# A change to a kernel

A Trainium2 kernel in Tile. Each change is traced through the code before it is run; then its result is given, and at the end why.

## The kernel

This version passes the check below.

~~~python
from contextlib import ExitStack
import concourse.bass as bass
import concourse.tile as tile
from concourse import mybir
from concourse.bass import ds, ts
from concourse.masks import make_identity
from concourse._compat import with_exitstack
F32 = mybir.dt.float32
AF = mybir.ActivationFunctionType
ALU = mybir.AluOpType
PSUM = bass.MemoryType.PSUM
P = 128
TB = 512
OFF = 4
EPS = 1e-5
PP0 = -1e38
@with_exitstack
def tile_rwkv_attn_hadamard_ffn(
    ctx: ExitStack,
    tc: tile.TileContext,
    x: bass.AP,
    vecs: bass.AP,
    wrT: bass.AP,
    wkT: bass.AP,
    wvT: bass.AP,
    woT: bass.AP,
    w1T: bass.AP,
    w2T: bass.AP,
    w3T: bass.AP,
    had: bass.AP,
    out: bass.AP,
    n_batch: int,
):
    nc = tc.nc
    NT, C = x.shape
    F = w1T.shape[1]
    NB = C // P
    NF = F // P
    NTT = TB // P
    n_chunks = NT // TB
    per_batch = n_chunks // n_batch
    const = ctx.enter_context(tc.tile_pool(name="const", bufs=1))
    xpool = ctx.enter_context(tc.tile_pool(name="xpool", bufs=2 * NTT))
    mixp = ctx.enter_context(tc.tile_pool(name="mixp", bufs=6))
    rkvp = ctx.enter_context(tc.tile_pool(name="rkvp", bufs=NB))
    one = ctx.enter_context(tc.tile_pool(name="one", bufs=1))
    hp = ctx.enter_context(tc.tile_pool(name="hp", bufs=2))
    small = ctx.enter_context(tc.tile_pool(name="small", bufs=3))
    ps = ctx.enter_context(tc.tile_pool(name="ps", bufs=4, space=PSUM))
    ps_acc = ctx.enter_context(tc.tile_pool(name="ps_acc", bufs=NTT, space=PSUM))
    def load_x(i):
        tiles = []
        for t in range(NTT):
            xt = xpool.tile([P, C], F32, tag="x", name=f"x_{i}_{t}")
            nc.sync.dma_start(out=xt, in_=x[ds(i * TB + t * P, P), :])
            tiles.append(xt)
        return tiles
    x_next = load_x(0)
    vec = const.tile([P, 5, NB], F32, name="vec")
    nc.sync.dma_start(out=vec, in_=vecs.rearrange("p (v c) -> p v c", v=5))
    def load_square(w, name):
        t = const.tile([P, NB, C], F32, name=name)
        nc.sync.dma_start(out=t, in_=w.rearrange("(b p) h -> p b h", p=P))
        return t
    wr, wk, wv = load_square(wrT, "wr"), load_square(wkT, "wk"), load_square(wvT, "wv")
    had_sb = const.tile([P, P], F32, name="had_sb")
    nc.sync.dma_start(out=had_sb, in_=had)
    w2 = []
    for j in range(NF):
        t = const.tile([P, C], F32, name=f"w2_{j}")
        nc.sync.dma_start(out=t, in_=w2T[ts(j, P), :])
        w2.append(t)
    w1, w3 = [], []
    NG = 4
    FG = F // NG
    for g in range(NG):
        for lst, w, nm in ((w1, w1T, "w1"), (w3, w3T, "w3")):
            t = const.tile([P, NB, FG], F32, name=f"{nm}_{g}")
            nc.sync.dma_start(out=t, in_=w[:, ts(g, FG)].rearrange("(b p) h -> p b h", p=P))
            lst.append(t)
    wo = load_square(woT, "wo")
    ident = const.tile([P, P], F32, name="ident")
    make_identity(nc, ident)
    neg_half = const.tile([P, 1], F32, name="neg_half")
    nc.gpsimd.memset(neg_half, -0.5)
    omm = const.tile([P, 3, NB], F32, name="omm")
    nc.vector.tensor_scalar(omm, vec[:, 0:3, :], -1.0, 1.0, ALU.mult, ALU.add)
    weff = const.tile([P, NB], F32, name="weff")
    nc.scalar.activation(weff, vec[:, 3, :], AF.Exp)
    nc.vector.tensor_scalar(weff, weff, -1.0, None, ALU.mult)
    carry = [const.tile([P, 3], F32, name=f"carry_{h}") for h in range(NB)]
    xnT = one.tile([P, NB, OFF + TB], F32, name="xnT")
    def layernorm(i, t, xt):
        stats = small.tile([P, nc.vector.BN_STATS_DIM], F32, tag="stats", name=f"st_{i}_{t}")
        mv = small.tile([P, nc.vector.BN_AGGR_DIM], F32, tag="mv", name=f"mv_{i}_{t}")
        rstd = small.tile([P, 1], F32, tag="rstd", name=f"rstd_{i}_{t}")
        nc.vector.bn_stats(out=stats, in_=xt)
        nc.vector.bn_aggr(out=mv, in_=stats)
        nc.vector.tensor_scalar(rstd, mv[:, 1:2], EPS, None, ALU.add)
        nc.gpsimd.tensor_tensor(rstd, rstd, neg_half, ALU.pow)
        xn = mixp.tile([P, C], F32, tag="mix", name=f"xn_{i}_{t}")
        nc.vector.tensor_scalar(xn, xt, mv[:, 0:1], rstd, ALU.subtract, ALU.mult)
        return xn
    def transposed(i, t, xn):
        pt = ps.tile([P, NB, P], F32, tag="mm", name=f"pt_{i}_{t}")
        for c in range(NB):
            nc.tensor.transpose(pt[:, c, :], xn[:, ts(c, P)], ident)
        nc.scalar.copy(xnT[:, :, ds(OFF + t * P, P)], pt)
    def token_before(i):
        if i % per_batch == 0:
            nc.vector.memset(xnT[:, :, OFF - 1 : OFF], 0.0)
        else:
            nc.vector.tensor_copy(xnT[:, :, OFF - 1 : OFF], xnT[:, :, OFF + TB - 1 : OFF + TB])
    def mixed(i, kind):
        tiles = []
        for c in range(NB):
            m = mixp.tile([P, TB], F32, tag="mix", name=f"mix_{i}_{kind}_{c}")
            nc.scalar.activation(m, xnT[:, c, OFF - 1 : OFF - 1 + TB], AF.Copy, scale=omm[:, kind, c : c + 1])
            nc.vector.scalar_tensor_tensor(
                m, xnT[:, c, OFF : OFF + TB], vec[:, kind, c : c + 1], m, ALU.mult, ALU.add
            )
            tiles.append(m)
        return tiles
    def projected(i, kind, mix):
        w, tag = ((wr, "r"), (wk, "k"), (wv, "v"))[kind]
        res = []
        for h in range(NB):
            pp = ps.tile([P, TB], F32, tag="mm", name=f"p{tag}_{i}_{h}")
            for c in range(NB):
                nc.tensor.matmul(pp, lhsT=w[:, c, ts(h, P)], rhs=mix[c], start=(c == 0), stop=(c == NB - 1))
            t = rkvp.tile([P, TB], F32, tag=tag, name=f"{tag}_{i}_{h}")
            if kind == 0:
                nc.scalar.activation(t, pp, AF.Sigmoid)
            else:
                nc.scalar.copy(t, pp)
            res.append(t)
        return res
    def wkv(i, h, r, k, v):
        w_h, u_h = weff[:, h : h + 1], vec[:, 4, h : h + 1]
        st = one.tile([P, 3, TB + 1], F32, tag="st", name=f"state_{i}_{h}")
        e = one.tile([P, 3, TB], F32, tag="e", name=f"e_{i}_{h}")
        pp, aa, bb = st[:, 0, :], st[:, 1, :], st[:, 2, :]
        pp0, pp1 = pp[:, 0:TB], pp[:, 1 : TB + 1]
        e1b, e2b, e1 = e[:, 0, :], e[:, 1, :], e[:, 2, :]
        tt, stt, scan = nc.vector.tensor_tensor, nc.vector.scalar_tensor_tensor, nc.vector.tensor_tensor_scan
        nc.vector.tensor_copy(st[:, :, 0:1], carry[h].unsqueeze(2))
        scan(pp1, w_h.to_broadcast([P, TB]), k, pp[:, 0:1], ALU.add, ALU.max)
        tt(e2b, k, pp1, ALU.subtract)
        stt(e1b, pp0, w_h, pp1, ALU.add, ALU.subtract)
        stt(e1, k, u_h, pp0, ALU.add, ALU.max)
        stt(k, k, u_h, e1, ALU.add, ALU.subtract)
        tt(e1, pp0, e1, ALU.subtract)
        nc.scalar.activation(e, e, AF.Exp)
        nc.scalar.activation(k, k, AF.Exp)
        yield
        tt(aa[:, 1 : TB + 1], e2b, v, ALU.mult)
        scan(aa[:, 1 : TB + 1], e1b, aa[:, 1 : TB + 1], aa[:, 0:1], ALU.mult, ALU.add)
        scan(bb[:, 1 : TB + 1], e1b, e2b, bb[:, 0:1], ALU.mult, ALU.add)
        nc.vector.tensor_copy(carry[h].unsqueeze(2), st[:, :, TB : TB + 1])
        tt(v, k, v, ALU.mult)
        yield
        num, den = e1b, e2b
        tt(den, e1, bb[:, 0:TB], ALU.mult)
        tt(den, den, k, ALU.add)
        nc.vector.reciprocal(den, den)
        tt(num, e1, aa[:, 0:TB], ALU.mult)
        tt(num, num, v, ALU.add)
        tt(r, r, num, ALU.mult)
        tt(r, r, den, ALU.mult)
        yield
    def up(i, j):
        g0, jj = j // (NF // NG), j % (NF // NG)
        pg = ps.tile([P, TB], F32, tag="mm", name=f"pg_{i}_{j}")
        pu = ps.tile([P, TB], F32, tag="mm", name=f"pu_{i}_{j}")
        for pt, w in ((pg, w1[g0]), (pu, w3[g0])):
            for c in range(NB):
                nc.tensor.matmul(
                    pt, lhsT=w[:, c, ts(jj, P)], rhs=xnT[:, c, OFF : OFF + TB], start=(c == 0), stop=(c == NB - 1)
                )
        hid = hp.tile([P, TB], F32, tag="hid", name=f"hid_{i}_{j}")
        nc.scalar.activation(hid, pg, AF.Sigmoid)
        nc.vector.tensor_tensor(hid, hid, pg, ALU.mult)
        nc.vector.tensor_tensor(hid, hid, pu, ALU.mult)
        return hid
    def down(j, hid, acc):
        for t in range(NTT):
            nc.tensor.matmul(acc[t], lhsT=hid[:, ts(t, P)], rhs=w2[j], start=(j == 0), stop=False)
    def fold_hadamard():
        cur = list(w2)
        spare = [mixp.tile([P, C], F32, tag="mix", name=f"fold_{s}") for s in range(2)]
        temps = list(spare)
        s = 1
        while s < NF:
            for a in range(NF):
                if a & s:
                    continue
                b = a | s
                d = spare.pop(0)
                nc.vector.tensor_tensor(d, cur[a], cur[b], ALU.subtract)
                nc.vector.tensor_tensor(cur[a], cur[a], cur[b], ALU.add)
                spare.append(cur[b])
                cur[b] = d
            s *= 2
        homes = [t for t in spare if not any(t is m for m in temps)]
        order = sorted(range(NF), key=lambda j: not any(cur[j] is m for m in temps))
        for j in order:
            home = homes.pop(0) if any(cur[j] is m for m in temps) else cur[j]
            pw = ps.tile([P, C], F32, tag="mm", name=f"pw_{j}")
            nc.tensor.matmul(pw, lhsT=had_sb, rhs=cur[j], start=True, stop=True)
            nc.scalar.mul(home, pw, 1.0 / float(F) ** 0.5)
            w2[j] = home
    token_before(0)
    for t in range(NTT):
        transposed(0, t, layernorm(0, t, x_next[t]))
    mix_r = mixed(0, 0)
    for i in range(n_chunks):
        x_cur = x_next
        if i % per_batch == 0:
            for h in range(NB):
                nc.vector.memset(carry[h][:, 0:1], PP0)
                nc.vector.memset(carry[h][:, 1:3], 0.0)
        r = projected(i, 0, mix_r)
        k = projected(i, 1, mixed(i, 1))
        v = projected(i, 2, mixed(i, 2))
        if i == 0:
            fold_hadamard()
        last = i + 1 == n_chunks
        if not last:
            x_next = load_x(i + 1)
        pieces = (None for h in range(NB) for _ in wkv(i, h, r[h], k[h], v[h]))
        acc = [ps_acc.tile([P, C], F32, tag="acc", name=f"acc_{i}_{t}") for t in range(NTT)]
        hid, xn = None, []
        for j in range(NF):
            new = up(i, j)
            next(pieces, None)
            if hid is not None:
                down(j - 1, hid, acc)
            hid = new
            if not last and j >= NF - NTT:
                xn.append(layernorm(i + 1, j - (NF - NTT), x_next[j - (NF - NTT)]))
        for _ in pieces:
            pass
        if not last:
            token_before(i + 1)
            for t in range(NTT):
                transposed(i + 1, t, xn[t])
            mix_r = mixed(i + 1, 0)
        down(NF - 1, hid, acc)
        for t in range(NTT):
            for h in range(NB):
                nc.tensor.matmul(acc[t], lhsT=r[h][:, ts(t, P)], rhs=wo[:, h, :], start=False, stop=(h == NB - 1))
            nc.vector.tensor_tensor(x_cur[t], acc[t], x_cur[t], ALU.add)
            nc.sync.dma_start(out=out[ds(i * TB + t * P, P), :], in_=x_cur[t])
def kernel(**inputs):
    import numpy as np
    import concourse.bacc as bacc
    from concourse.bass_utils import run_bass_kernel_spmd
    a = {n.split("_", 1)[1]: np.asarray(v) for n, v in inputs.items()}
    x = a["attn_x"]
    B, T, C = x.shape
    vecs = np.stack([a["attn_" + n] for n in ("mu_r", "mu_k", "mu_v", "wkv_w", "wkv_u")])
    vecs = vecs.reshape(5, C // P, P).transpose(2, 0, 1).reshape(P, 5 * (C // P))
    had = np.ones((1, 1), np.float32)
    while had.shape[0] < P:
        had = np.block([[had, had], [had, -had]])
    arrays = {
        "x": x.reshape(B * T, C),
        "vecs": vecs,
        "wrT": a["attn_Wr"].T,
        "wkT": a["attn_Wk"].T,
        "wvT": a["attn_Wv"].T,
        "woT": a["attn_Wo"].T,
        "w1T": a["ffn_W1"].T,
        "w2T": a["ffn_W2"].T,
        "w3T": a["ffn_W3"].T,
        "had": had,
    }
    arrays = {n: np.ascontiguousarray(v) for n, v in arrays.items()}
    nc = bacc.Bacc("TRN2", target_bir_lowering=False, num_devices=1)
    args = {
        n: nc.dram_tensor(n, v.shape, mybir.dt.from_np(v.dtype), kind="ExternalInput").ap() for n, v in arrays.items()
    }
    out = nc.dram_tensor("out", (B * T, C), F32, kind="ExternalOutput").ap()
    with tile.TileContext(nc) as tc:
        tile_rwkv_attn_hadamard_ffn(tc, **args, out=out, n_batch=B)
    r = run_bass_kernel_spmd(nc, [arrays], core_ids=[0])
    return r.results[0]["out"].reshape(B, T, C)
~~~

## The check

Each version is built for the chip and then run in the instruction-level simulator with its race detector on. The run must end, and the outputs must be finite and agree with the reference within bounds. A version can fail by a data race, a semaphore race, a deadlock, NaN or inf, wrong values, a read of memory that it has not written, or a refusal by the build. The simulator fills memory that was never written with NaN and refuses most reads of bytes that still belong to an earlier tile. Tile gives a tile its slot at its first write; tiles of one tag take their slots in the order in which the code first writes them, while other ready work may be reordered; a deadlock over slots is found when the kernel is built.

## Change 1, to the kernel above

~~~diff
--- before.py
+++ after.py
@@ -3,22 +3,33 @@
 import concourse.tile as tile
 from concourse import mybir
 from concourse.bass import ds, ts
-from concourse.masks import make_identity
 from concourse._compat import with_exitstack
 F32 = mybir.dt.float32
 AF = mybir.ActivationFunctionType
 ALU = mybir.AluOpType
 PSUM = bass.MemoryType.PSUM
+DRAM = bass.MemoryType.DRAM
 P = 128
-TB = 512
+H = 512
+TB = 2 * H
+TP = TB // P
 OFF = 4
 EPS = 1e-5
 PP0 = -1e38
+class InOrder:
+    def __init__(self, tc, engine):
+        self.tc, self.engine = tc, engine
+    def __getattr__(self, op):
+        issue = getattr(self.engine, op)
+        def ordered(*args, **kwargs):
+            return self.tc.keep_in_program_order(issue(*args, **kwargs))
+        return ordered
 @with_exitstack
 def tile_rwkv_attn_hadamard_ffn(
     ctx: ExitStack,
     tc: tile.TileContext,
     x: bass.AP,
+    xT: bass.AP,
     vecs: bass.AP,
     wrT: bass.AP,
     wkT: bass.AP,
@@ -28,229 +39,326 @@
     w2T: bass.AP,
     w3T: bass.AP,
     had: bass.AP,
-    out: bass.AP,
+    outT: bass.AP,
     n_batch: int,
 ):
     nc = tc.nc
     NT, C = x.shape
     F = w1T.shape[1]
     NB = C // P
+    KH = NB // 2
     NF = F // P
-    NTT = TB // P
-    n_chunks = NT // TB
-    per_batch = n_chunks // n_batch
+    ND = NF + NB
+    n_blocks = NT // TB
+    per_batch = n_blocks // n_batch
+    pe, dve, act, pool, sp = (InOrder(tc, e) for e in (nc.tensor, nc.vector, nc.scalar, nc.gpsimd, nc.sync))
     const = ctx.enter_context(tc.tile_pool(name="const", bufs=1))
-    xpool = ctx.enter_context(tc.tile_pool(name="xpool", bufs=2 * NTT))
-    mixp = ctx.enter_context(tc.tile_pool(name="mixp", bufs=6))
-    rkvp = ctx.enter_context(tc.tile_pool(name="rkvp", bufs=NB))
-    one = ctx.enter_context(tc.tile_pool(name="one", bufs=1))
-    hp = ctx.enter_context(tc.tile_pool(name="hp", bufs=2))
-    small = ctx.enter_context(tc.tile_pool(name="small", bufs=3))
-    ps = ctx.enter_context(tc.tile_pool(name="ps", bufs=4, space=PSUM))
-    ps_acc = ctx.enter_context(tc.tile_pool(name="ps_acc", bufs=NTT, space=PSUM))
-    def load_x(i):
-        tiles = []
-        for t in range(NTT):
-            xt = xpool.tile([P, C], F32, tag="x", name=f"x_{i}_{t}")
-            nc.sync.dma_start(out=xt, in_=x[ds(i * TB + t * P, P), :])
-            tiles.append(xt)
-        return tiles
-    x_next = load_x(0)
+    ring_a = ctx.enter_context(tc.tile_pool(name="ring_a", bufs=3))
+    ring_b = ctx.enter_context(tc.tile_pool(name="ring_b", bufs=2))
+    small = ctx.enter_context(tc.tile_pool(name="small", bufs=2))
+    ps = ctx.enter_context(tc.tile_pool(name="ps", bufs=1, space=PSUM))
+    dram = ctx.enter_context(tc.tile_pool(name="dram", bufs=1, space=DRAM))
+    up_w = dram.tile([NF, P, 7, KH, P], F32, name="up_w")
+    down_w = dram.tile([NB, P, NF, P], F32, name="down_w")
+    stat_d = dram.tile([n_blocks, 2, TB], F32, name="stat_d")
+    hid = const.tile([P, NF, TB], F32, name="hid")
+    xnT = const.tile([P, NB, OFF + TB], F32, name="xnT")
+    tf = const.tile([P, 4, KH, H], F32, name="tf")
+    r_sb, k_sb, v_sb = (const.tile([P, NB, TB], F32, name=n) for n in ("r_sb", "k_sb", "v_sb"))
+    sa, sb = (const.tile([P, OFF + TB], F32, name=n) for n in ("sa", "sb"))
+    e1b, e1 = (const.tile([P, TB], F32, name=n) for n in ("e1b", "e1"))
+    banks = [ps.tile([P, H], F32, name=f"bank{b}") for b in range(8)]
+    turn = [0]
+    def bank():
+        turn[0] += 1
+        return banks[(turn[0] - 1) % 8]
+    x_tok = k_sb.rearrange("p b t -> p (b t)").rearrange("p (t c) -> p t c", c=C)
+    spread = v_sb[:, 0:2, :]
+    stage = [v_sb[:, 2 + s // 2, ts(s % 2, H)] for s in range(4)]
+    mix_of = {1: tf.rearrange("p f k t -> p (f k t)").rearrange("p (b t) -> p b t", t=TB)}
+    mix_of[2], mix_of[0] = hid[:, NF // 2 : NF // 2 + NB, :], hid[:, NF // 2 + NB : NF, :]
     vec = const.tile([P, 5, NB], F32, name="vec")
-    nc.sync.dma_start(out=vec, in_=vecs.rearrange("p (v c) -> p v c", v=5))
-    def load_square(w, name):
-        t = const.tile([P, NB, C], F32, name=name)
-        nc.sync.dma_start(out=t, in_=w.rearrange("(b p) h -> p b h", p=P))
-        return t
-    wr, wk, wv = load_square(wrT, "wr"), load_square(wkT, "wk"), load_square(wvT, "wv")
+    omm = const.tile([P, 3, NB], F32, name="omm")
+    weff = const.tile([P, NB], F32, name="weff")
     had_sb = const.tile([P, P], F32, name="had_sb")
-    nc.sync.dma_start(out=had_sb, in_=had)
-    w2 = []
-    for j in range(NF):
-        t = const.tile([P, C], F32, name=f"w2_{j}")
-        nc.sync.dma_start(out=t, in_=w2T[ts(j, P), :])
-        w2.append(t)
-    w1, w3 = [], []
-    NG = 4
-    FG = F // NG
-    for g in range(NG):
-        for lst, w, nm in ((w1, w1T, "w1"), (w3, w3T, "w3")):
-            t = const.tile([P, NB, FG], F32, name=f"{nm}_{g}")
-            nc.sync.dma_start(out=t, in_=w[:, ts(g, FG)].rearrange("(b p) h -> p b h", p=P))
-            lst.append(t)
-    wo = load_square(woT, "wo")
-    ident = const.tile([P, P], F32, name="ident")
-    make_identity(nc, ident)
-    neg_half = const.tile([P, 1], F32, name="neg_half")
-    nc.gpsimd.memset(neg_half, -0.5)
-    omm = const.tile([P, 3, NB], F32, name="omm")
-    nc.vector.tensor_scalar(omm, vec[:, 0:3, :], -1.0, 1.0, ALU.mult, ALU.add)
-    weff = const.tile([P, NB], F32, name="weff")
-    nc.scalar.activation(weff, vec[:, 3, :], AF.Exp)
-    nc.vector.tensor_scalar(weff, weff, -1.0, None, ALU.mult)
-    carry = [const.tile([P, 3], F32, name=f"carry_{h}") for h in range(NB)]
-    xnT = one.tile([P, NB, OFF + TB], F32, name="xnT")
-    def layernorm(i, t, xt):
-        stats = small.tile([P, nc.vector.BN_STATS_DIM], F32, tag="stats", name=f"st_{i}_{t}")
-        mv = small.tile([P, nc.vector.BN_AGGR_DIM], F32, tag="mv", name=f"mv_{i}_{t}")
-        rstd = small.tile([P, 1], F32, tag="rstd", name=f"rstd_{i}_{t}")
-        nc.vector.bn_stats(out=stats, in_=xt)
-        nc.vector.bn_aggr(out=mv, in_=stats)
-        nc.vector.tensor_scalar(rstd, mv[:, 1:2], EPS, None, ALU.add)
-        nc.gpsimd.tensor_tensor(rstd, rstd, neg_half, ALU.pow)
-        xn = mixp.tile([P, C], F32, tag="mix", name=f"xn_{i}_{t}")
-        nc.vector.tensor_scalar(xn, xt, mv[:, 0:1], rstd, ALU.subtract, ALU.mult)
-        return xn
-    def transposed(i, t, xn):
-        pt = ps.tile([P, NB, P], F32, tag="mm", name=f"pt_{i}_{t}")
-        for c in range(NB):
-            nc.tensor.transpose(pt[:, c, :], xn[:, ts(c, P)], ident)
-        nc.scalar.copy(xnT[:, :, ds(OFF + t * P, P)], pt)
+    neg_half = const.tile([P, TP], F32, name="neg_half")
+    carry = const.tile([P, NB, 3], F32, name="carry")
+    def load_tokens(i):
+        sp.dma_start(out=x_tok, in_=x[ds(i * TB, TB), :].rearrange("(p t) c -> p t c", p=P))
+    def load_channels(i):
+        sp.dma_start(out=xnT[:, :, OFF : OFF + TB], in_=xT[:, ds(i * TB, TB)].rearrange("(b p) t -> p b t", p=P))
+    def statistics(i):
+        st = small.tile([P, TP, nc.vector.BN_STATS_DIM], F32, tag="st", name=f"st_{i}")
+        mv = small.tile([P, TP, nc.vector.BN_AGGR_DIM], F32, tag="mv", name=f"mv_{i}")
+        rs = small.tile([P, 2, TP], F32, tag="rs", name=f"rs_{i}")
+        for t in range(TP):
+            dve.bn_stats(out=st[:, t, :], in_=x_tok[:, t, :])
+        for t in range(TP):
+            dve.bn_aggr(out=mv[:, t, :], in_=st[:, t, :])
+        dve.tensor_scalar(rs[:, 0, :], mv[:, :, 1], EPS, None, ALU.add)
+        pool.tensor_tensor(rs[:, 0, :], rs[:, 0, :], neg_half, ALU.pow)
+        dve.scalar_tensor_tensor(rs[:, 1, :], mv[:, :, 0], -1.0, rs[:, 0, :], ALU.mult, ALU.mult)
+        sp.dma_start(out=stat_d[i].rearrange("s (p t) -> p s t", p=P), in_=rs)
+        sp.dma_start(out=spread, in_=stat_d[i].unsqueeze(0).to_broadcast([P, 2, TB]))
     def token_before(i):
         if i % per_batch == 0:
-            nc.vector.memset(xnT[:, :, OFF - 1 : OFF], 0.0)
+            dve.memset(xnT[:, :, OFF - 1 : OFF], 0.0)
         else:
-            nc.vector.tensor_copy(xnT[:, :, OFF - 1 : OFF], xnT[:, :, OFF + TB - 1 : OFF + TB])
-    def mixed(i, kind):
-        tiles = []
-        for c in range(NB):
-            m = mixp.tile([P, TB], F32, tag="mix", name=f"mix_{i}_{kind}_{c}")
-            nc.scalar.activation(m, xnT[:, c, OFF - 1 : OFF - 1 + TB], AF.Copy, scale=omm[:, kind, c : c + 1])
-            nc.vector.scalar_tensor_tensor(
-                m, xnT[:, c, OFF : OFF + TB], vec[:, kind, c : c + 1], m, ALU.mult, ALU.add
+            dve.tensor_copy(xnT[:, :, OFF - 1 : OFF], xnT[:, :, OFF + TB - 1 : OFF + TB])
+    def normalize():
+        for b in range(NB):
+            eng = dve if b < KH else pool
+            for s, op in ((0, ALU.mult), (1, ALU.add)):
+                xb = xnT[:, b, OFF : OFF + TB]
+                eng.tensor_tensor(xb, xb, spread[:, s, :], op)
+    def mixed(kind):
+        m = mix_of[kind]
+        for b in range(NB):
+            act.activation(m[:, b, :], xnT[:, b, OFF - 1 : OFF - 1 + TB], AF.Copy, scale=omm[:, kind, b : b + 1])
+            dve.scalar_tensor_tensor(
+                m[:, b, :], xnT[:, b, OFF : OFF + TB], vec[:, kind, b : b + 1], m[:, b, :], ALU.mult, ALU.add
             )
-            tiles.append(m)
-        return tiles
-    def projected(i, kind, mix):
-        w, tag = ((wr, "r"), (wk, "k"), (wv, "v"))[kind]
-        res = []
-        for h in range(NB):
-            pp = ps.tile([P, TB], F32, tag="mm", name=f"p{tag}_{i}_{h}")
-            for c in range(NB):
-                nc.tensor.matmul(pp, lhsT=w[:, c, ts(h, P)], rhs=mix[c], start=(c == 0), stop=(c == NB - 1))
-            t = rkvp.tile([P, TB], F32, tag=tag, name=f"{tag}_{i}_{h}")
-            if kind == 0:
-                nc.scalar.activation(t, pp, AF.Sigmoid)
-            else:
-                nc.scalar.copy(t, pp)
-            res.append(t)
-        return res
-    def wkv(i, h, r, k, v):
+    def load_square(i, kind):
+        t = ring_b.tile([P, NB, C], F32, tag="b", name=f"w_{i}_{kind}")
+        sp.dma_start(out=t, in_=(wrT, wkT, wvT)[kind].rearrange("(b p) h -> p b h", p=P))
+        return t
+    def projected(kind, w, h, half):
+        pt = bank()
+        for b in range(NB):
+            pe.matmul(
+                pt, lhsT=w[:, b, ts(h, P)], rhs=mix_of[kind][:, b, ts(half, H)], start=(b == 0), stop=(b == NB - 1)
+            )
+        dst = (r_sb, k_sb, v_sb)[kind][:, h, ts(half, H)]
+        if kind == 0:
+            act.activation(dst, pt, AF.Tanh, scale=0.5)
+        else:
+            act.copy(dst, pt)
+    def wkv(h):
         w_h, u_h = weff[:, h : h + 1], vec[:, 4, h : h + 1]
-        st = one.tile([P, 3, TB + 1], F32, tag="st", name=f"state_{i}_{h}")
-        e = one.tile([P, 3, TB], F32, tag="e", name=f"e_{i}_{h}")
-        pp, aa, bb = st[:, 0, :], st[:, 1, :], st[:, 2, :]
-        pp0, pp1 = pp[:, 0:TB], pp[:, 1 : TB + 1]
-        e1b, e2b, e1 = e[:, 0, :], e[:, 1, :], e[:, 2, :]
-        tt, stt, scan = nc.vector.tensor_tensor, nc.vector.scalar_tensor_tensor, nc.vector.tensor_tensor_scan
-        nc.vector.tensor_copy(st[:, :, 0:1], carry[h].unsqueeze(2))
-        scan(pp1, w_h.to_broadcast([P, TB]), k, pp[:, 0:1], ALU.add, ALU.max)
-        tt(e2b, k, pp1, ALU.subtract)
-        stt(e1b, pp0, w_h, pp1, ALU.add, ALU.subtract)
-        stt(e1, k, u_h, pp0, ALU.add, ALU.max)
+        r, k, v = r_sb[:, h, :], k_sb[:, h, :], v_sb[:, h, :]
+        a0, a1, b0, b1 = sa[:, OFF - 1 : OFF - 1 + TB], sa[:, OFF : OFF + TB], sb[:, OFF - 1 : OFF - 1 + TB], sb[:, OFF : OFF + TB]
+        first_a, first_b, last_a, last_b = a0[:, 0:1], b0[:, 0:1], a1[:, TB - 1 : TB], b1[:, TB - 1 : TB]
+        tt, stt, scan, copy = dve.tensor_tensor, dve.scalar_tensor_tensor, dve.tensor_tensor_scan, dve.tensor_copy
+        cy = [carry[:, h, n : n + 1] for n in range(3)]
+        def exp(t):
+            act.activation(t, t, AF.Exp)
+        copy(first_a, cy[0])
+        scan(a1, w_h.to_broadcast([P, TB]), k, first_a, ALU.add, ALU.max)
+        tt(b1, k, a1, ALU.subtract)
+        yield
+        stt(e1b, a0, w_h, a1, ALU.add, ALU.subtract)
+        stt(e1, k, u_h, a0, ALU.add, ALU.max)
         stt(k, k, u_h, e1, ALU.add, ALU.subtract)
-        tt(e1, pp0, e1, ALU.subtract)
-        nc.scalar.activation(e, e, AF.Exp)
-        nc.scalar.activation(k, k, AF.Exp)
-        yield
-        tt(aa[:, 1 : TB + 1], e2b, v, ALU.mult)
-        scan(aa[:, 1 : TB + 1], e1b, aa[:, 1 : TB + 1], aa[:, 0:1], ALU.mult, ALU.add)
-        scan(bb[:, 1 : TB + 1], e1b, e2b, bb[:, 0:1], ALU.mult, ALU.add)
-        nc.vector.tensor_copy(carry[h].unsqueeze(2), st[:, :, TB : TB + 1])
+        tt(e1, a0, e1, ALU.subtract)
+        copy(cy[0], last_a)
+        yield lambda: exp(b1), lambda: exp(e1b), lambda: exp(k), lambda: exp(e1)
+        copy(first_a, cy[1])
+        tt(a1, b1, v, ALU.mult)
+        scan(a1, e1b, a1, first_a, ALU.mult, ALU.add)
+        copy(cy[1], last_a)
+        yield
+        copy(first_b, cy[2])
+        scan(b1, e1b, b1, first_b, ALU.mult, ALU.add)
+        copy(cy[2], last_b)
         tt(v, k, v, ALU.mult)
         yield
-        num, den = e1b, e2b
-        tt(den, e1, bb[:, 0:TB], ALU.mult)
+        num, den = e1, e1b
+        tt(den, e1, b0, ALU.mult)
         tt(den, den, k, ALU.add)
-        nc.vector.reciprocal(den, den)
-        tt(num, e1, aa[:, 0:TB], ALU.mult)
+        yield
+        for half in range(2):
+            dve.reciprocal(den[:, ts(half, H)], den[:, ts(half, H)])
+            yield
+        tt(num, e1, a0, ALU.mult)
         tt(num, num, v, ALU.add)
-        tt(r, r, num, ALU.mult)
-        tt(r, r, den, ALU.mult)
-        yield
-    def up(i, j):
-        g0, jj = j // (NF // NG), j % (NF // NG)
-        pg = ps.tile([P, TB], F32, tag="mm", name=f"pg_{i}_{j}")
-        pu = ps.tile([P, TB], F32, tag="mm", name=f"pu_{i}_{j}")
-        for pt, w in ((pg, w1[g0]), (pu, w3[g0])):
-            for c in range(NB):
-                nc.tensor.matmul(
-                    pt, lhsT=w[:, c, ts(jj, P)], rhs=xnT[:, c, OFF : OFF + TB], start=(c == 0), stop=(c == NB - 1)
+        yield
+        stt(r, r, 1.0, num, ALU.add, ALU.mult)
+        stt(r, r, 0.5, den, ALU.mult, ALU.mult)
+        yield
+    def half_of(kh, half):
+        return xnT[:, kh * KH : (kh + 1) * KH, OFF + half * H : OFF + (half + 1) * H]
+    b11, b12, b21, b22 = half_of(0, 0), half_of(0, 1), half_of(1, 0), half_of(1, 1)
+    t1, t2, t3, t4 = (tf[:, n] for n in range(4))
+    def token_forms():
+        sub = ALU.subtract
+        pool.tensor_tensor(t1, b12, b11, sub)
+        pool.tensor_tensor(t2, b22, t1, sub)
+        pool.tensor_tensor(t3, b22, b12, sub)
+        pool.tensor_tensor(t4, b21, t2, sub)
+    def load_forms(i, j):
+        t = ring_a.tile([P, 7, KH, P], F32, tag="a", name=f"up_{i}_{j}")
+        if i:
+            sp.dma_start(out=t, in_=up_w[j])
+            return t
+        for n, w, kh in ((0, w1T, 0), (1, w1T, 1), (6, w3T, 0), (3, w3T, 1)):
+            src = w[kh * KH * P : (kh + 1) * KH * P, ts(j, P)]
+            sp.dma_start(out=t[:, n], in_=src.rearrange("(b p) h -> p b h", p=P))
+        sub = ALU.subtract
+        pool.tensor_tensor(t[:, 4], t[:, 6], t[:, 3], ALU.add)
+        pool.tensor_tensor(t[:, 5], t[:, 4], t[:, 0], sub)
+        pool.tensor_tensor(t[:, 2], t[:, 1], t[:, 5], sub)
+        pool.tensor_tensor(t[:, 6], t[:, 0], t[:, 6], sub)
+        return t
+    def up(i, j, w, tail, steps):
+        def product(pt, form, right, start):
+            for b in range(KH):
+                pe.matmul(
+                    pt, lhsT=w[:, form, b, :], rhs=right[:, b, :], start=start and b == 0, stop=b == KH - 1,
+                    skip_group_check=True,
                 )
-        hid = hp.tile([P, TB], F32, tag="hid", name=f"hid_{i}_{j}")
-        nc.scalar.activation(hid, pg, AF.Sigmoid)
-        nc.vector.tensor_tensor(hid, hid, pg, ALU.mult)
-        nc.vector.tensor_tensor(hid, hid, pu, ALU.mult)
-        return hid
-    def down(j, hid, acc):
-        for t in range(NTT):
-            nc.tensor.matmul(acc[t], lhsT=hid[:, ts(t, P)], rhs=w2[j], start=(j == 0), stop=False)
+        h0, h1 = hid[:, j, 0:H], hid[:, j, H:TB]
+        s5 = small.tile([P, H], F32, tag="s5", name=f"s5_{i}_{j}")
+        pa, pf, pb, pc, pd = (bank() for _ in range(5))
+        product(pa, 0, b11, True)
+        act.copy(pb, pa)
+        product(pf, 4, t1, True)
+        act.copy(s5, pf)
+        product(pb, 5, t2, False)
+        act.copy(pc, pb)
+        for f in tail:
+            f()
+        product(pa, 1, b21, False)
+        act.activation(h0, pa, AF.Tanh, scale=0.5)
+        product(pb, 6, t3, False)
+        act.copy(pd, pb)
+        dve.scalar_tensor_tensor(h0, h0, 1.0, pa, ALU.add, ALU.mult)
+        steps()
+        dve.tensor_tensor(pb, pb, s5, ALU.add)
+        product(pc, 2, b22, False)
+        dve.tensor_tensor(pc, pc, s5, ALU.add)
+        product(pd, 3, t4, False)
+        steps()
+        return (
+            lambda: act.activation(h1, pc, AF.Tanh, scale=0.5),
+            lambda: dve.tensor_tensor(h0, h0, pd, ALU.mult),
+            lambda: dve.scalar_tensor_tensor(h1, h1, 1.0, pc, ALU.add, ALU.mult),
+            lambda: dve.tensor_tensor(h1, h1, pb, ALU.mult),
+        )
     def fold_hadamard():
-        cur = list(w2)
-        spare = [mixp.tile([P, C], F32, tag="mix", name=f"fold_{s}") for s in range(2)]
-        temps = list(spare)
-        s = 1
-        while s < NF:
-            for a in range(NF):
-                if a & s:
+        Q = C // 2
+        area = hid[:, 0:5, :].rearrange("p a t -> p (a t)")[:, 0 : (NF + 2) * Q].rearrange("p (s q) -> p s q", q=Q)
+        for q in range(2):
+            sp.dma_start(out=area[:, 0:NF, :], in_=w2T[:, ts(q, Q)].rearrange("(j p) c -> p j c", p=P))
+            cur, spare = list(range(NF)), [NF, NF + 1]
+            s = 1
+            while s < NF:
+                for a in range(NF):
+                    if a & s:
+                        continue
+                    b = a | s
+                    d = spare.pop(0)
+                    xa, xb = area[:, cur[a], :], area[:, cur[b], :]
+                    dve.tensor_tensor(area[:, d, :], xa, xb, ALU.subtract)
+                    dve.tensor_tensor(xa, xa, xb, ALU.add)
+                    spare.append(cur[b])
+                    cur[b] = d
+                s *= 2
+                yield
+            for n in range(NF // 2 + 1):
+                pair = area[:, 2 * n : 2 * n + 2, :].rearrange("p s q -> p (s q)")
+                pt = bank()
+                pe.matmul(pt, lhsT=had_sb, rhs=pair, start=True, stop=True)
+                act.mul(pair, pt, 0.5 / float(F) ** 0.5)
+            for j in range(NF):
+                src = area[:, cur[j], :].rearrange("p (m c) -> p m c", c=P)
+                sp.dma_start(out=down_w[2 * q : 2 * q + 2, :, j, :].rearrange("m p c -> p m c"), in_=src)
+            yield
+    def load_down(i, m):
+        t = ring_b.tile([P, ND, P], F32, tag="b", name=f"dw_{i}_{m}")
+        sp.dma_start(out=t[:, 0:NF, :], in_=down_w[m])
+        sp.dma_start(out=t[:, NF:ND, :], in_=woT[:, ts(m, P)].rearrange("(b p) c -> p b c", p=P))
+        return t
+    def down(i, m, half, w):
+        slot = 2 * (m % 2) + half
+        res = stage[slot]
+        sp.dma_start(out=res, in_=xT[ts(m, P), ds(i * TB + half * H, H)])
+        pt = bank()
+        for n in range(ND):
+            right = hid[:, n, ts(half, H)] if n < NF else r_sb[:, n - NF, ts(half, H)]
+            pe.matmul(pt, lhsT=w[:, n, :], rhs=right, start=(n == 0), stop=(n == ND - 1))
+        dve.tensor_tensor(res, pt, res, ALU.add)
+        sp.dma_start(out=outT[ts(m, P), ds(i * TB + half * H, H)], in_=res)
+    load_tokens(0)
+    load_channels(0)
+    sp.dma_start(out=vec, in_=vecs.rearrange("p (v c) -> p v c", v=5))
+    sp.dma_start(out=had_sb, in_=had)
+    w_next = load_square(0, 1)
+    pool.memset(neg_half, -0.5)
+    statistics(0)
+    dve.tensor_scalar(omm, vec[:, 0:3, :], -1.0, 1.0, ALU.mult, ALU.add)
+    act.activation(weff, vec[:, 3, :], AF.Exp)
+    dve.tensor_scalar(weff, weff, -1.0, None, ALU.mult)
+    token_before(0)
+    normalize()
+    mixed(1)
+    fold = fold_hadamard()
+    for i in range(n_blocks):
+        last = i + 1 == n_blocks
+        if i % per_batch == 0:
+            dve.memset(carry[:, :, 0:1], PP0)
+            dve.memset(carry[:, :, 1:3], 0.0)
+        exps, todo = [], []
+        def recurrence():
+            for h in range(NB):
+                yield from wkv(h)
+        pieces = recurrence()
+        def step():
+            todo.extend(next(pieces, None) or ())
+        def exponentials(n=2):
+            for _ in range(min(n, len(todo))):
+                todo.pop(0)()
+        for kind, after in ((1, 2), (2, 0), (0, None)):
+            w = w_next
+            if after is not None:
+                w_next = load_square(i, after)
+                mixed(after)
+            if kind == 2:
+                token_forms()
+            for n in range(2 * NB):
+                projected(kind, w, n // 2, n % 2)
+                if i == 0 and kind != 1 and n % 2:
+                    next(fold, None)
+                if i and kind == 2 and n in (2, 5):
+                    step()
+                if i and kind == 0 and n in (1, 4, 7):
+                    exponentials()
+                    step()
+        for _ in fold:
+            pass
+        forms = [load_forms(i, 0), load_forms(i, 1)]
+        tail = ()
+        def steps():
+            exponentials()
+            if len(todo) < 3:
+                step()
+        for j in range(NF):
+            if j + 2 < NF:
+                forms.append(load_forms(i, j + 2))
+            if j == NF - 2:
+                w_next = load_down(i, 0)
+            tail = up(i, j, forms[j], tail, steps)
+        for f in tail:
+            f()
+        for _ in range(9 * NB):
+            exponentials(4)
+            step()
+        if not last:
+            load_tokens(i + 1)
+        for m in range(NB):
+            w = w_next
+            w_next = load_down(i, m + 1) if m + 1 < NB else None if last else load_square(i + 1, 1)
+            for half in range(2):
+                down(i, m, half, w)
+                if last:
                     continue
-                b = a | s
-                d = spare.pop(0)
-                nc.vector.tensor_tensor(d, cur[a], cur[b], ALU.subtract)
-                nc.vector.tensor_tensor(cur[a], cur[a], cur[b], ALU.add)
-                spare.append(cur[b])
-                cur[b] = d
-            s *= 2
-        homes = [t for t in spare if not any(t is m for m in temps)]
-        order = sorted(range(NF), key=lambda j: not any(cur[j] is m for m in temps))
-        for j in order:
-            home = homes.pop(0) if any(cur[j] is m for m in temps) else cur[j]
-            pw = ps.tile([P, C], F32, tag="mm", name=f"pw_{j}")
-            nc.tensor.matmul(pw, lhsT=had_sb, rhs=cur[j], start=True, stop=True)
-            nc.scalar.mul(home, pw, 1.0 / float(F) ** 0.5)
-            w2[j] = home
-    token_before(0)
-    for t in range(NTT):
-        transposed(0, t, layernorm(0, t, x_next[t]))
-    mix_r = mixed(0, 0)
-    for i in range(n_chunks):
-        x_cur = x_next
-        if i % per_batch == 0:
-            for h in range(NB):
-                nc.vector.memset(carry[h][:, 0:1], PP0)
-                nc.vector.memset(carry[h][:, 1:3], 0.0)
-        r = projected(i, 0, mix_r)
-        k = projected(i, 1, mixed(i, 1))
-        v = projected(i, 2, mixed(i, 2))
-        if i == 0:
-            fold_hadamard()
-        last = i + 1 == n_chunks
-        if not last:
-            x_next = load_x(i + 1)
-        pieces = (None for h in range(NB) for _ in wkv(i, h, r[h], k[h], v[h]))
-        acc = [ps_acc.tile([P, C], F32, tag="acc", name=f"acc_{i}_{t}") for t in range(NTT)]
-        hid, xn = None, []
-        for j in range(NF):
-            new = up(i, j)
-            next(pieces, None)
-            if hid is not None:
-                down(j - 1, hid, acc)
-            hid = new
-            if not last and j >= NF - NTT:
-                xn.append(layernorm(i + 1, j - (NF - NTT), x_next[j - (NF - NTT)]))
-        for _ in pieces:
-            pass
-        if not last:
-            token_before(i + 1)
-            for t in range(NTT):
-                transposed(i + 1, t, xn[t])
-            mix_r = mixed(i + 1, 0)
-        down(NF - 1, hid, acc)
-        for t in range(NTT):
-            for h in range(NB):
-                nc.tensor.matmul(acc[t], lhsT=r[h][:, ts(t, P)], rhs=wo[:, h, :], start=False, stop=(h == NB - 1))
-            nc.vector.tensor_tensor(x_cur[t], acc[t], x_cur[t], ALU.add)
-            nc.sync.dma_start(out=out[ds(i * TB + t * P, P), :], in_=x_cur[t])
+                if (m, half) == (0, 0):
+                    token_before(i + 1)
+                    load_channels(i + 1)
+                    statistics(i + 1)
+                if (m, half) == (1, 1):
+                    normalize()
+                if (m, half) == (2, 1):
+                    mixed(1)
 def kernel(**inputs):
     import numpy as np
     import concourse.bacc as bacc
@@ -265,6 +373,7 @@
         had = np.block([[had, had], [had, -had]])
     arrays = {
         "x": x.reshape(B * T, C),
+        "xT": x.reshape(B * T, C).T,
         "vecs": vecs,
         "wrT": a["attn_Wr"].T,
         "wkT": a["attn_Wk"].T,
@@ -280,8 +389,8 @@
     args = {
         n: nc.dram_tensor(n, v.shape, mybir.dt.from_np(v.dtype), kind="ExternalInput").ap() for n, v in arrays.items()
     }
-    out = nc.dram_tensor("out", (B * T, C), F32, kind="ExternalOutput").ap()
+    out = nc.dram_tensor("out", (C, B * T), F32, kind="ExternalOutput").ap()
     with tile.TileContext(nc) as tc:
-        tile_rwkv_attn_hadamard_ffn(tc, **args, out=out, n_batch=B)
+        tile_rwkv_attn_hadamard_ffn(tc, **args, outT=out, n_batch=B)
     r = run_bass_kernel_spmd(nc, [arrays], core_ids=[0])
-    return r.results[0]["out"].reshape(B, T, C)
+    return r.results[0]["out"].T.reshape(B, T, C)
~~~

### Trace

1. Hunks in order.
 - Header: `make_identity` goes. `DRAM`, `H = 512`, `TB = 1024`, `TP = 8` and the wrapper `InOrder` come in.
 - Signature: `xT` is a new input and `out` becomes `outT`.
 - Pools and buffers: new rings `ring_a` (3) and `ring_b` (2), eight PSUM tiles `bank0..7`, DRAM tiles `up_w`, `down_w`, `stat_d`, and fixed SBUF tiles `hid`, `xnT`, `tf`, `r_sb`, `k_sb`, `v_sb`, `sa`, `sb`, `e1b`, `e1`, with aliases `x_tok`, `spread`, `stage`, `mix_of`.
 - Layernorm: `statistics` goes through `stat_d`, and `normalize` works in channel layout.
 - Projections: weights are reloaded through tag `b`, and the sigmoid becomes a tanh.
 - `wkv`: in place on `sa`, `sb`, `e1b`, `e1`.
 - `token_forms`, `load_forms`, `up`: seven products on five banks.
 - `fold_hadamard`, `load_down`, `down`: the down weights go through `down_w`.
 - Main loop and host code: new order, transposed output.

2. Shapes. `mix_of[0]` is `hid[:, NF // 2 + NB : NF, :]` and must hold NB rows, so NF = 4·NB. With the passing code's one-bank `[P, C]` output and the two-quarter split by `Q = C // 2`, C = 512, NB = 4, KH = 2, NF = 16 and ND = 20 fit every view. `area` takes 18·256 = 4608 of the 5·1024 elements in `hid[:, 0:5]`. Rows 0-4 do not meet `mix_of[2]` (8-11) or `mix_of[0]` (12-15).

3. Space, in bytes per partition.
 - `hid` 65536, `xnT` 16448, `tf` 16384, r/k/v 49152, `sa`+`sb` 8224, `e1b`+`e1` 8192.
 - `ring_a` 3·7168 = 21504 and `ring_b` 2·10240 = 20480.
 - `s5` 4096, the small statistics tiles 640, the constants 736.
 - The sum is 211392. The Trainium skill's SBUF page gives 224 KiB less 16 KiB of scratch, which is about 208 KiB. It fits by about 1,400, and rounding to 32 bytes costs about 100. PSUM holds eight tiles of 2 KiB, which is exactly eight banks.

4. Is `start=False` onto a bank that ScalarE filled an overwrite? `act.copy(pb, pa)` is followed by `product(pb, 5, t2, False)`. The Trainium skill's PSUM page says that engine writes leave the written-bits alone, so the bits must already be set. The projections make 24 calls to `bank()`, and each runs matmuls over all 512 columns and 128 partitions. Every bank's bits are therefore set before the first `up`, and a later `start=True` group sets them again over the whole bank. The sum accumulates.

5. Bank rotation over `up`. If one trip has banks 0-4 for pa, pf, pb, pc, pd, the next has 5, 6, 7, 0, 1. The previous tail still reads 3 (pc), 4 (pd) and 2 (pb). The new trip writes 5, 6, 7, 0 before `for f in tail`, and 1 only afterwards. No pending value is lost.

6. Algebra of the seven products. With A11, A12 from w1 and A21, A22 from w3, the forms are S1 = slot 4, S2 = slot 5, S4 = slot 2, S3 = slot 6. The token forms are T1, T2, T3 and B21−T2. Then pa = P1+P2 and pb becomes P1+P6+P7+P5. pc is P1+P6+P5+P3, and pd is P1+P6+P7 plus A22·(B21−T2). These are C11, C22, C12 and C21. The gate halves are pa and pc, the up halves pd and pb, as `h0` and `h1` use them. The factor 2 of `(1 + tanh)·x` is met by `0.5 / float(F) ** 0.5`, and for r by the 0.5 in the last `stt`. The values close.

7. Who writes the DRAM tiles before their reads?
 - `stat_d[i]`: written by `out=stat_d[i].rearrange(...)`, then read into `spread`. Closed.
 - `down_w`: written by `out=down_w[2 * q : 2 * q + 2, :, j, :]` for q = 0, 1 and j = 0..15, all NB·NF blocks. `for _ in fold: pass` finishes that before the first `load_down`. Closed.
 - `up_w`: the read is `sp.dma_start(out=t, in_=up_w[j])` under `if i:`. The other branch loads four slices from `w1T` and `w3T`, makes slots 4, 5, 2, 6 on GpSimd, and ends with `return t`. No line has `up_w` as an output. The name occurs twice in all: its allocation and that read.

8. Trips over `load_forms`. At i = 0, j = 0..15, each `t` is built in `ring_a`, used by `up(0, j, ...)`, and its slot is taken by the load three further on. Nothing keeps the forms. At i = 1, `forms = [load_forms(i, 0), load_forms(i, 1)]` reads `up_w[0]` and `up_w[1]`, each 128·7·2·128 floats that no instruction ever wrote. The read happens whenever `n_blocks` is at least 2. NT is not printed, but `per_batch`, `load_tokens(i + 1)` and the `if i` branches all serve several blocks. The tile has no first write. The bytes are unwritten whichever stage notices.

9. Remaining aliases, briefly.
 - `x_tok` on `k_sb` is reloaded only after `for _ in range(9 * NB)`, and `wkv` yields nine times a head, so k is finished.
 - `spread` covers `v_sb` rows 0-1 and `stage` rows 2-3, with no overlap.
 - `mix_of[1]` is `tf`. `token_forms` overwrites it at kind 2, after the kind 1 matmuls in program order, with the dependency tracked.
 - `sa` and `sb` read column OFF−1 only after `copy(first_a, ...)` or `copy(first_b, ...)`.
 - In the fold, slots 16 and 17 are written as `d` before the pair matmul reads all 18.

10. Ring order and engines. Tag `b`: the kind 0 load takes the kind 1 slot after those matmuls, and `load_down(i, 0)` takes the kind 2 slot, so there is no cycle. GpSimd's operands are all SBUF. Each VectorE instruction has at most one PSUM input: `pb` with `s5`, `pc` with `s5`, `h0` with `pd`. Those close. `keep_in_program_order` is not printed, and nothing is rested on it.

11. Weighing. The one fault found is certain on every schedule once there is a second block: block 1's up weights come from `up_w`, which has a reader and no writer. As a forecast, the check should stop at a read of never-written memory, either when the tile is resolved or when the transfer reads it. If the read were let through, NaN filling would be the second possibility. A pass would need a single block.

Verdict before the run: it reads memory that it has not written, or goes out of bounds (chance of passing: 4 in 100).

### Result

The version produced NaN or inf.

~~~text
NonfiniteError: up_w_72 has 229376 nan elements, 100%
~~~

## Trying a fix

Steps 7 and 8 of the trace found this fault. The message's 229376 NaN elements, 100%, equal 128·7·2·128, one whole `up_w[j]` block as block 1 loads it. The repair must store the seven finished forms during block 0, where `load_forms` still holds them.

~~~diff
--- before.py
+++ after.py
@@ -199,4 +199,5 @@
         pool.tensor_tensor(t[:, 2], t[:, 1], t[:, 5], sub)
         pool.tensor_tensor(t[:, 6], t[:, 0], t[:, 6], sub)
+        sp.dma_start(out=up_w[j], in_=t)
         return t
     def up(i, j, w, tail, steps):
~~~

The store follows the last GpSimd form, covers all seven slots, and runs for each of the 16 values of j before block 1 reads them. Shapes match and no SBUF is added. On the in-order sync queue it waits for GpSimd work whose inputs were loaded earlier, so no cycle appears. The slot is now also held until the store ends. The remaining risk is a fault in later blocks that the NaN hid. Chance of passing: 88 in 100.

The patched version passed the check.

The run confirms that one store after the last GpSimd form ends the NaN, and that no second fault shows in the check; the patched version was not run on a chip. The patch cures the fault and keeps the change whole. It gives up a little freedom: the slot in `ring_a` is held until the store has read it. The same store could stand at the start of `up` under `i == 0`.

## Why change 1 failed

The rule that decides the case is the check's own: memory that was never written holds NaN. The missing write comes from the code. Before the change, `w1` and `w3` were `const` tiles, loaded once into SBUF and kept there for every chunk, so later trips had no scratch copy to depend on.

A chip would be harmed too (not run): the code makes blocks after the first multiply by whatever bytes lie in that DRAM, so the feed-forward part of those blocks' outputs would not come from `w1T` and `w3T`.

The trace in hindsight. The forecast was right about the failure and its cause, but not about the form in which the check would report it. Steps 7 and 8 decided it, by searching for any line with `up_w` as an output. Step 11 put a stop at the read first and NaN second; the message reports the NaN. Step 8 left open "whichever stage notices": the build went through although the tile has no first write, and the simulator's fill showed the fault. The count confirms KH = 2 from step 2, and the failure settles that more than one block ran. The patched version passed with the store alone added, which bears out that this was the one fault the check could find. Step 3 rests on the unprinted sizes of `BN_STATS_DIM` and `BN_AGGR_DIM`, and step 2 on an inferred C. Step 9 did not examine the deferred exponentials queued in `todo`.

To carry over. When a change adds a DRAM scratch tensor that a first loop trip should fill and later trips read, find the lines that have it as an output and check that every index read was written before that read.
